# A change to a kernel

A Trainium2 kernel in raw Bass. Each change is traced through the code before it is run; then its result is given, and at the end why.

## The inputs

From the reference program:

~~~python
kernel_name = 'mk_lm_tower_d1_tok_ids768_r4_644d17'
~~~

The reference program's inputs, by name, type and shape:

~~~text
x: int32 [32, 256]
L0_tok_embedding: float32 [8000, 192]
L0_tok_pos_enc: float32 [256, 192]
L0_tok_ln_g: float32 [4, 192]
L0_tok_ln_b: float32 [4, 192]
L0_tok_Win: float32 [4, 384, 192]
L0_tok_b_in: float32 [4, 384]
L0_tok_convw: float32 [4, 192, 4]
L0_tok_convb: float32 [4, 192]
L0_tok_Wd: float32 [4, 192, 192]
L0_tok_bd: float32 [4, 192]
L0_tok_WB: float32 [4, 192, 192]
L0_tok_bB: float32 [4, 192]
L0_tok_WC: float32 [4, 192, 192]
L0_tok_bC: float32 [4, 192]
L0_tok_Wout: float32 [4, 192, 192]
L0_tok_bout: float32 [4, 192]
L0_attn_wq: float32 [192, 192]
L0_attn_bq: float32 [192]
L0_attn_wk: float32 [192, 192]
L0_attn_bk: float32 [192]
L0_attn_wv: float32 [192, 192]
L0_attn_bv: float32 [192]
L0_attn_wo: float32 [192, 192]
L0_attn_bo: float32 [192]
L0_ffn_weight_t: int8 [192, 192]
L0_ffn_bias: float32 [192]
~~~

## The kernel

This version passes the check below. Parts that the changes do not touch are left out, as marked.

~~~python
from contextlib import ExitStack
import numpy as np
import concourse.bass as bass
from concourse import mybir
F32 = mybir.dt.float32
I32 = mybir.dt.int32
U32 = mybir.dt.uint32
BF16 = mybir.dt.bfloat16
ALU = mybir.AluOpType
ACT = mybir.ActivationFunctionType
AX = mybir.AxisListType.X
P = 128
D = 192
HI, LO = 128, 64
S = 256
CT = 4
NV = 12
(V_G, V_B, V_BU, V_BV, V_W0, V_W1, V_W2, V_W3, V_CB, V_BD, V_BB, V_BC) = range(NV)
UV_H, UV_L, UV_V, UV_COLS = 0, 128, 256, 384
# ... lines 20 to 23 left out
R = 4
# ... lines 25 to 34 left out
def build(nc, tokens, embedding, pos_enc, w_uv_d, w_z_d, w_o_d, gain_d, vec_d, bout, w_qkv_d, b_qkv_d, w_out_d,
          b_out_d, w_ffn_d, b_ffn_d, rope_d, out):
    L = w_uv_d.shape[1]
# ... lines 38 to 41 left out
    FIRST, BUFFERS = 10, 4
    with ExitStack() as ctx:
# ... lines 44 to 47 left out
        def sem(name):
            return ctx.enter_context(nc.semaphore(name))
        vec = sb("vec", [P, L, 2, NV])
        gain = sb("gain", [P, L, 3, 2])
# ... lines 52 to 74 left out
        emb = rows_memory.enter_context(nc.sbuf_tensor("emb", [P, BUFFERS, CT * D], F32))
        raw_qkv = emb[:, 0:3, 0:3 * D]
        layers_memory = ctx.enter_context(ExitStack())
        def sa(name, shape, dt=F32):
            return layers_memory.enter_context(nc.sbuf_tensor(name, shape, dt))
        raw_uv = sa("raw_uv", [P, 3, UV_COLS])
        raw_z = sa("raw_z", [P, 2, Z_COLS])
        gain_rows = sa("gain_rows", [P, 2, P])
        sums = sa("sums", [P, 2, UV_COLS])
# ... lines 84 to 89 stand in the diff
        w_z_rest = sa("w_z_rest", [P, 2, 2, Z_COLS], F32R)
        ucr_h = sa("ucr_h", [P, 2, 2 * S], F32R)
        ucr_l = sa("ucr_l", [P, 2, 2 * S], F32R)
        ucr_r = sa("ucr_r", [P, 2, 2 * S], F32R)
        w_o = sa("w_o", [P, L, 2, D])
        stats = sa("stats", [P, CT, 6])
        mv = sa("mv", [P, CT, 2])
        lnt = sa("lnt", [P, 3, CT])
        rstd = sa("rstd", [P, 2, CT])
        u_h = sa("u_h", [P, 2, S + 3])
        u_l = sa("u_l", [P, S + 3])
        uc_h = sa("uc_h", [P, 2, 2, S])
        uc_l = sa("uc_l", [P, 2, S])
        sv_h = sa("sv_h", [P, 2, 2 * S])
        sv_l = sa("sv_l", [P, 2, S])
        dc_h = sa("dc_h", [P, 2, 2, S])
        dc_l = sa("dc_l", [P, 2, S])
        inp_h = sa("inp_h", [P, 2, S])
        inp_l = sa("inp_l", [P, S])
        hs_h = sa("hs_h", [P, 2, S])
        hs_l = sa("hs_l", [P, S])
        cb_l = sa("cb_l", [P, 2, S])
        hc_h = sa("hc_h", [P, 2 * S])
        hc_l = sa("hc_l", [P, S])
        ysb = sa("ysb", [P, 2, CT])
# ... lines 115 to 141 left out
        (B_UH, B_ZH, B_BH, B_BL, B_VH, B_UVL, B_ZCL, B_CH) = [banks[i // 2][:, i % 2, :] for i in range(8)]
# ... lines 143 to 157 left out
        s_first = [sem(f"s_first{k}") for k in range(FIRST)]
        s_rows = [sem(f"s_rows{k}") for k in range(2)]
        s_pos = sem("s_pos")
        s_wo = sem("s_wo")
        s_bo = [sem(f"s_bo{k}") for k in range(2)]
        s_layer = [sem(f"s_layer{l}") for l in range(L)]
        gain_spread = sem("gain_spread")
        sums_step = sem("sums_step")
        sums_ready = sem("sums_ready")
# ... lines 167 to 172 stand in the diff
        qkv_means = sem("qkv_means")
        qkv_centred = sem("qkv_centred")
        qkv_rounded = sem("qkv_rounded")
        qkv_split = sem("qkv_split")
        stats_done = sem("stats_done")
        var_ready = sem("var_ready")
        ln_step = sem("ln_step")
        rstd_ready = sem("rstd_ready")
        xs_rounded = sem("xs_rounded")
# ... lines 182 to 222 left out
        def half(b):
            return slice(b * LO, (b + 1) * LO)
# ... lines 225 to 242 left out
                            l * NCH + base - lag + 2 * j, l, base - lag + 2 * j, (base - lag) % 2), l, None)
                for m in range(l * NCH + last, (l + 1) * NCH):
                    step(lambda lag, m=m: item(m - lag), l, m - l * NCH)
            for m in range(ITEMS, ITEMS + 3):
                step(lambda lag, m=m: item(m - lag), L, m - ITEMS)
        def item(n):
            return (n, n // NCH, n % NCH, n % 2) if 0 <= n < ITEMS else None
        def first_of_layer(it):
            return isinstance(it[0], int) and it[2] == 0
# ... lines 252 to 258 stand in the diff
        def prepared(l, k, place):
            return l + 1 if k == place + (PREP_LATER if l == 0 else 0) and l + 1 < L else None
        SEQ = NT // 2
        LEAD2 = 10
        EARLY = 2
        def steps2(eng, step):
            for m in range(EARLY, LEAD2):
                step(lambda lag, m=m: m if lag is None else seq(m - lag))
            with eng.Fori(0, (SEQ - LEAD2) // 2) as j:
# ... lines 268 to 276 left out
        B_W, B_S, B_ST, B_OT, B_OT2 = (B_VH, B_UVL), (B_BH, B_BL), (B_UH, B_ZH), B_ZCL, B_CH
# ... lines 278 to 288 left out
        def _(sp):
            sp.dma_start(tok_i[:], tokens).then_inc(s_tok, 16)
            sp.dma_start(pos[:], pos_enc.rearrange("(h p) d -> p h d", p=P)).then_inc(s_pos, 16)
            sp.dma_start(gain[:], gain_d).then_inc(s_w, 16)
            sp.dma_start(vec[:], vec_d).then_inc(s_w, 16)
            def layer_loads(l):
                wait(sp, w_split, 4 * l)
                sp.dma_start(raw_uv[:], w_uv_d[:, l]).then_inc(s_layer[l], 16)
# ... lines 297 to 310 left out
            for k, (lo, hi) in enumerate(((0, P), (P, D))):
# ... lines 312 to 344 left out
        def _(pool):
# ... lines 346 to 350 left out
            def fetch(n):
# ... lines 352 to 355 left out
                for k in range(CT):
# ... lines 357 to 362 left out
                    else:
                        nc.gpsimd.indirect_dma_start(out=x[:, row * D:(row + 1) * D], out_offset=None, in_=embedding,
                                                     in_offset=of_row, compute_op=ALU.add).then_inc(s_rows[s], 16)
            for k, value in enumerate((EPS, -0.5, 1.5)):
                nc.gpsimd.memset(const[:, k, :], value).then_inc(s_zero, 1)
            def split_weights(l):
                s = l % 2
                pool.wait_ge(w_rounded, 5 * (l + 1))
                for k in range(2):
                    nc.gpsimd.tensor_tensor(w_uv_rest[:, s, k, :], raw_uv[:, k, :], w_uv[:, s, k, :].bitcast(F32),
                                            ALU.subtract).then_inc(w_split, 1)
                for k in range(2):
                    nc.gpsimd.tensor_tensor(w_z_rest[:, s, k, :], raw_z[:, k, :], w_z[:, s, k, :].bitcast(F32),
                                            ALU.subtract).then_inc(w_split, 1)
            def weight_sums(l):
                pool.wait_ge(means_done, l)
                pool.wait_ge(s_layer[l], W_LAYER)
                for j in range(2):
                    nc.gpsimd.tensor_tensor(sums[:, j, :], raw_uv[:, 0, :],
                                            gain[:, l, 0, j:j + 1].broadcast_to([P, UV_COLS]), ALU.mult
                                            ).then_inc(sums_step, 1)
                    nc.gpsimd.tensor_tensor(sums_low[:, j, :], raw_uv[0:LO, 1, :],
                                            gain[0:LO, l, 1, j:j + 1].broadcast_to([LO, UV_COLS]), ALU.mult
                                            ).then_inc(sums_step, 1)
                for j in range(2):
# ... lines 388 to 393 stand in the diff
                    return
                n, l, c, s = it
                ve, y, a = lnt[:, 0, :], lnt[:, 1, :], lnt[:, 2, :]
                wait(pool, var_ready, n + 1)
                wait(pool, xs_ready, n - 1)
                nc.gpsimd.tensor_tensor(ve, mv[:, :, 1], const[:, 0, :], ALU.add).then_inc(ln_step, 1)
                wait(pool, ln_step, LN * n + 1)
                nc.gpsimd.tensor_tensor(y, ve, const[:, 1, :], ALU.pow).then_inc(ln_step, 1)
                wait(pool, ln_step, LN * n + 2)
                nc.gpsimd.tensor_tensor(a, y, y, ALU.mult).then_inc(ln_step, 1)
                wait(pool, ln_step, LN * n + 3)
                nc.gpsimd.tensor_tensor(a, a, ve, ALU.mult).then_inc(ln_step, 1)
                wait(pool, ln_step, LN * n + 4)
                nc.gpsimd.tensor_tensor(a, a, const[:, 1, :], ALU.mult).then_inc(ln_step, 1)
                wait(pool, ln_step, LN * n + 5)
                nc.gpsimd.tensor_tensor(a, a, const[:, 2, :], ALU.add).then_inc(ln_step, 1)
                wait(pool, ln_step, LN * n + 6)
                nc.gpsimd.tensor_tensor(rstd[:, s, :], y, a, ALU.mult).then_inc(rstd_ready, 1)
            def bias_rows(it, prompt):
# ... lines 413 to 419 left out
                rows = x[:, bass.ds(c * CT * D, CT * D)].rearrange("p (k d) -> p k d", d=D)
                nc.gpsimd.tensor_tensor(rows, rows, bo_row[:, l, :][:, None, :].broadcast_to([P, CT, D]),
                                        ALU.add).then_inc(x_biased, 1)
# ... lines 423 to 430 left out
            def add_rows(n, bias, sem_):
                r = x[:, bass.ds(n * 2 * D, 2 * D)].rearrange("p (k d) -> p k d", d=D)
                nc.gpsimd.tensor_tensor(r, r, bias[:][:, None, :].broadcast_to([P, 2, D]), ALU.add).then_inc(sem_, 1)
            def inverse_deviation2(m):
# ... lines 435 to 440 left out
                nc.gpsimd.tensor_tensor(ve, mv2[:, :, 1], const[:, 0, :], ALU.add).then_inc(ln2_step, 1)
# ... lines 442 to 444 left out
                nc.gpsimd.tensor_tensor(a, y, y, ALU.mult).then_inc(ln2_step, 1)
                wait(pool, ln2_step, LN * m + 3)
                nc.gpsimd.tensor_tensor(a, a, ve, ALU.mult).then_inc(ln2_step, 1)
                wait(pool, ln2_step, LN * m + 4)
                nc.gpsimd.tensor_tensor(a, a, const[:, 1, :], ALU.mult).then_inc(ln2_step, 1)
                wait(pool, ln2_step, LN * m + 5)
                nc.gpsimd.tensor_tensor(a, a, const[:, 2, :], ALU.add).then_inc(ln2_step, 1)
                wait(pool, ln2_step, LN * m + 6)
                nc.gpsimd.tensor_tensor(rstd2[:], y, a, ALU.mult).then_inc(rstd2_ready, 1)
# ... lines 454 to 457 left out
            def round_rows2(it):
# ... lines 459 to 461 left out
                nc.gpsimd.tensor_tensor(xs1[:, s, :, 0:D], x[:, bass.ds(n * 2 * D, 2 * D)].rearrange("p (k d) -> p k d", d=D),
                                        rstd2[:, 0:2][:, :, None].broadcast_to([P, 2, D]), ALU.mult
                                        ).then_inc(xs1_rounded, 1)
            def rotate(it, t):
# ... lines 466 to 469 left out
                for i in range(2):
                    nc.gpsimd.tensor_tensor(rot[:, 0, :, i, :], w[:, :, 1 - i, :],
                                            rope[:, 1, t, i, :][:, None, :].broadcast_to([P, 2 * H, R]), ALU.mult)
                nc.gpsimd.tensor_tensor(rot[:, 1], w,
                                        rope[:, 0, t][:, None, :, :].broadcast_to([P, 2 * H, 2, R]),
                                        ALU.mult).then_inc(roped, 1)
                wait(pool, roped, 4 * n + 2 * t + 1)
                nc.gpsimd.tensor_tensor(w, rot[:, 0], rot[:, 1], ALU.add).then_inc(roped, 1)
            def low_parts(s, t):
                for o, at_ in ((0, DH), (1, 2 * DH)):
                    last = nc.gpsimd.tensor_tensor(
                        parts[:, s, t, o, :, at_:at_ + DH],
                        qk_rows[:, s, t, o * D:(o + 1) * D].rearrange("p (h d) -> p h d", d=DH),
                        parts[:, s, t, o, :, 0:DH].bitcast(F32), ALU.subtract)
# ... lines 484 to 490 left out
            def step(at, l, k):
# ... lines 492 to 500 left out
                    if k == NCH - 3:
                        bias_rows(at(1), True)
                    if k == NCH - 2:
                        bias_rows(at(1), True)
                        bias_rows(at(0), True)
                    if k == NCH - 1:
                        bias_rows(at(0), True)
                else:
                    inverse_deviation(at(-1))
# ... lines 510 to 515 stand in the diff
                    inverse_deviation2(0)
                    rounded_there(0, seq(0))
                    round_rows2(seq(0))
                    pool.wait_ge(s_w2, W2_ALL)
                elif l == L and k == 1:
                    pool.wait_ge(xn1_ready, 1)
                    add_rows(0, b_out, x1_biased)
                    inverse_deviation2(1)
                    rounded_there(1, seq(1))
# ... lines 525 to 535 left out
            def step2(at):
# ... lines 537 to 542 left out
                if it is not None:
# ... lines 544 to 546 left out
                    nc.gpsimd.tensor_tensor(
                        v_aug[:, s, :, :, 0:DH], v_rows[:, s].rearrange("p k (h d) -> p k h d", d=DH),
                        b_qkv[:, 2 * D:3 * D].rearrange("p (h d) -> p h d", d=DH)[:, None].broadcast_to([P, 2, H, DH]),
                        ALU.add).then_inc(v_placed, 1)
# ... lines 551 to 572 left out
        def _(pe):
# ... lines 574 to 578 left out
            def means(l):
                pe.wait_ge(s_layer[l], W_LAYER)
                pe.wait_ge(gain_spread, 2)
                nc.tensor.matmul(B_VH[:, 0:UV_COLS], gain_rows[:, 0, :], raw_uv[:, 0, :], start=True, stop=False)
                nc.tensor.matmul(B_VH[:, 0:UV_COLS], gain_rows[0:LO, 1, :], raw_uv[0:LO, 1, :], start=False, stop=True)
                for g in range(3):
                    c = slice(g * P, (g + 1) * P)
                    o = B_VH[:, UV_COLS + g:UV_COLS + g + 1]
                    nc.tensor.matmul(o, raw_uv[:, 0, c], gain[:, l, 0, 1:2], start=True, stop=False)
                    last = nc.tensor.matmul(o, raw_uv[0:LO, 1, c], gain[0:LO, l, 1, 1:2], start=False, stop=True)
                last.then_inc(means_done, 1)
            def means_of_sums(l):
                pe.wait_ge(mean_spread, 1)
                pe.wait_ge(sums_ready, 2 * l)
                nc.tensor.matmul(B_ZCL[:, 0:UV_COLS], gain_rows[:, 0, :], sums[:, 0, :], start=True, stop=True)
                for g in range(3):
                    last = nc.tensor.matmul(B_ZCL[:, UV_COLS + g:UV_COLS + g + 1], sums[:, 1, g * P:(g + 1) * P],
                                            ones[:, 0:1], start=True, stop=True)
                last.then_inc(means_done, 1)
            def uv_product(l, col, out):
                c, s = slice(col, col + HI), l % 2
                passes = ((w_uv[:, s, 0, c], ht[0]), (w_uv[:, s, 1, c], ht[1]), (w_uv[:, s, 2, c], ht[2]),
                          (w_uv_rest[:, s, 0, c], ht[0]), (w_uv_rest[:, s, 1, c], ht[1]))
                for k, (w, r) in enumerate(passes):
                    last = nc.tensor.matmul(out[:], w, r[:], start=(k == 0), stop=(k == len(passes) - 1))
                return last
            def z_product(l, col, b, out):
                c, s = slice(col, col + HI), l % 2
                passes = ((w_z[:, s, 0, c], ucr_h), (w_z[:, s, 1, c], ucr_l), (w_z[:, s, 0, c], ucr_r),
                          (w_z_rest[:, s, 0, c], ucr_h), (w_z_rest[:, s, 1, c], ucr_l))
                for k, (w, r) in enumerate(passes):
                    last = nc.tensor.matmul(out[:], w, r[:, b, :], start=(k == 0), stop=(k == len(passes) - 1))
                return last
            def full_passes(l, col, s, q, out, last):
                c, w_s = slice(col, col + HI), l % 2
                passes = ((w_z[:, w_s, 0, c], ucr_h), (w_z[:, w_s, 1, c], ucr_l), (w_z[:, w_s, 0, c], ucr_r),
                          (w_z_rest[:, w_s, 0, c], ucr_h))
                for k, (w, r) in enumerate(passes):
                    done = nc.tensor.matmul(out, w, r[:, s, q], start=False, stop=last and k == len(passes) - 1,
                                            skip_group_check=True)
                return done
# ... lines 620 to 623 left out
            def seq_of(bank, b):
                return bank[:, b * S:(b + 1) * S]
            def low_passes(it, part):
# ... lines 627 to 629 left out
                if part == 0:
# ... lines 631 to 633 left out
                elif part == 1:
# ... lines 635 to 641 left out
            def uv(it):
                if it is None:
                    return
                n, l, c, s = it
                if first_of_layer(it):
                    pe.wait_ge(w_split, 4 * l + 2)
                wait(pe, ht_ready, n + 1)
                wait(pe, sv_l_ready, n)
                uv_product(l, UV_L, B_UVL).then_inc(ul_done, 1)
                wait(pe, sv_ready, n)
# ... lines 652 to 658 stand in the diff
                if first_of_layer(it):
                    pe.wait_ge(w_split, 4 * (l + 1))
                wait(pe, uc_ready, n + 1)
# ... lines 662 to 670 stand in the diff
                    return
                n, l, c, s = it
                wait(pe, xs_ready, n + 1)
                wait(pe, inp_step, 2 * (n - 2))
                for g in range(3):
                    if g == 2:
                        wait(pe, hc_step, 2 * (n - 2) - 1)
                    for k in range(CT):
                        last = nc.tensor.transpose(B_T[g][:, k * P:(k + 1) * P].bitcast(F32R),
                                                   xs[:, k, g * P:(g + 1) * P], identr[:])
                last.then_inc(t_done, 1)
            def rows(it, beside):
                if it is None:
                    for part in range(3):
                        low_passes(beside, part)
# ... lines 686 to 695 left out
                def high(k):
                    return slice(k * P, (k + 1) * P)
                def low(k):
                    return slice((k % 2) * P, (k % 2 + 1) * P)
                for k in range(CT):
                    if k == 2:
                        wait(pe, dh_ready, ahead(n, 2))
                    nc.tensor.matmul(out(k, False), sv_h[:, s, high(k)], w_o[:, l, 0, :], start=(k % 2 == 0), stop=False,
                                     skip_group_check=True)
                wait(pe, hc_step, 2 * (n + 1))
                for k in range(CT):
                    nc.tensor.matmul(out(k, True), hc_h[:, high(k)], ones[:, 0:1], start=False, stop=False,
                                     skip_group_check=True)
                low_passes(beside, 0)
                for k in (0, 2, 1, 3):
                    nc.tensor.matmul(out(k, False), sv_l[half(k // 2), s, low(k)], w_o[half(k // 2), l, 1, :],
                                     start=False, stop=True, skip_group_check=True)
                low_passes(beside, 1)
                for k in (0, 2, 1, 3):
                    last = nc.tensor.matmul(out(k, True), hc_l[half(k // 2), low(k)], ones[half(k // 2), 0:1],
# ... lines 716 to 718 left out
            def b_c(it):
# ... lines 720 to 722 left out
                both = slice(0, 2 * S)
                full_passes(l, B_H, s, both, B_BH[:], True)
                full_passes(l, B_LOW[0], s, slice(0, S), B_BL[:, 0:S], False)
                full_passes(l, B_LOW[1], s, slice(S, 2 * S), B_BL[:, 0:S], True).then_inc(b_done, 1)
                full_passes(l, C_H, s, both, B_CH[:], True).then_inc(c_done, 1)
            def qkv_mean(part):
                lo, hi = QKV_COLS[part]
                pe.wait_ge(s_w2, W2_ALL)
                pe.wait_ge(mean_spread, 1)
                nc.tensor.matmul(B_ZCL[:, 0:hi - lo], gain_rows[:, 0, :], raw_qkv[:, 0, lo:hi], start=True, stop=False)
                nc.tensor.matmul(B_ZCL[:, 0:hi - lo], gain_rows[0:LO, 1, :], raw_qkv[0:LO, 1, lo:hi], start=False,
                                 stop=True).then_inc(qkv_means, 1)
            means(0)
            def rows_turned(src, dst, idn):
                for k in range(2):
                    nc.tensor.transpose(dst[:, k * P:(k + 1) * P], src[:, k, 0:HI], idn)
                for k in range(2):
                    last = nc.tensor.transpose(dst[0:LO, S + k * P:S + (k + 1) * P], src[:, k, HI:D], idn)
                return last
            def both_rows_times(turned, w, cols, dst):
# ... lines 743 to 745 left out
                for k in range(2):
                    last = nc.tensor.matmul(dst[:, k * D:(k + 1) * D], turned[0:LO, S + k * P:S + (k + 1) * P],
                                            w[0:LO, 1, cols], start=False, stop=True, skip_group_check=True)
# ... lines 749 to 760 left out
            def scores(it, g):
# ... lines 762 to 766 left out
                for t in range(2):
                    for j in range(2):
                        q = slice(HS * j, HS * j + HS)
# ... lines 770 to 772 left out
            def scores_t(m, it, g):
# ... lines 774 to 784 left out
                for t in range(2):
                    for j in range(2):
                        q = slice(HS * j, HS * j + HS)
# ... lines 788 to 790 left out
            def values(it, p):
# ... lines 792 to 798 left out
                bank, c = ((B_OT, 0), (B_OT, S), (B_OT2, 0))[p]
                for t in range(2):
                    for h in range(4):
                        last = nc.tensor.matmul(bank[32 * h:32 * h + 32, c:c + S], v_aug[:, s, t, 4 * p + h, :],
# ... lines 803 to 815 left out
            def turn_x1(it, second):
# ... lines 817 to 820 left out
                for k, (t_, g_) in enumerate(X1_PARTS[4:] if second else X1_PARTS[:4]):
# ... lines 822 to 824 left out
            def qkv_product(t_, cols, dst):
                passes = ((0, w_qkv[:, 0, cols]), (1, w_qkv[:, 1, cols]), (2, w_qkv[:, 2, cols]),
                          (0, w_qkv_rest[:, 0, cols]), (1, w_qkv_rest[:, 1, cols]))
                for k, (g_, w) in enumerate(passes):
                    last = nc.tensor.matmul(dst, h1_t[:, t_, g_, :], w, start=(k == 0), stop=(k == len(passes) - 1))
                return last
            def project_qk(it, t):
# ... lines 832 to 835 left out
                qkv_product(t, slice(0, 2 * D), B_QK[t][:, 0:2 * D]).then_inc(qk_done, 1)
            def project_v(it):
# ... lines 838 to 840 left out
                for t in range(2):
                    last = qkv_product(t, slice(2 * D, 3 * D), B_V[:, t * D:(t + 1) * D])
# ... lines 843 to 858 left out
            def project_o(it):
# ... lines 860 to 863 left out
                both_rows_times(or_t, w_out, slice(0, D), B_WO).then_inc(wo_done, 1)
# ... lines 865 to 870 left out
            def feed_forward(it):
                if it is None:
                    return
                n, s = it
                wait(pe, xt_saved, n + 1)
                both_rows_times(xq_t, w_ffn, slice(0, D), B_FF).then_inc(ff_done, 1)
            def emptied(at, lag, sem_, count, add):
                it = at(lag)
                if it is not None:
                    wait(pe, sem_, count * it[0] + add)
            def step(at, l, k):
                first = l == L and k == 2
# ... lines 883 to 889 stand in the diff
                    pe.wait_ge(sv_ready, ITEMS)
                    turn_x1(seq(0), False)
                    turn_x1(seq(0), True)
                rows(at(4), at(3))
                if first:
                    project_qk(seq(0), 0)
                b_c(at(3))
                if first:
                    project_qk(seq(0), 1)
# ... lines 899 to 905 left out
                if (to := prepared(l, k, PREP_MEANS)) is not None:
                    wait(pe, decay_ready, at(3)[0] + 1)
                    means_of_sums(to)
            steps(pe, step)
            def step2(at):
# ... lines 911 to 913 left out
                if early:
                    rows(item(ITEMS - 1), None)
# ... lines 916 to 972 left out
        def _(act):
            act.wait_ge(s_ident, 2)
            act.activation(table[:], ident[:, 0:1], ACT.Sigmoid)
            act.activation(identr[:], ident[:], ACT.Identity).then_inc(s_identr, 1)
            act.wait_ge(s_w, 32)
            act.wait_ge(s_pad, 2)
            act.wait_ge(s_nbd, 1)
            def round_weights(l):
                s = l % 2
                wait(act, c_done, (l - 1) * NCH)
                act.wait_ge(s_layer[l], W_LAYER)
# ... lines 984 to 989 stand in the diff
                return vec[:, l, part, which:which + 1]
            def save_u(it, part):
                if it is None:
                    return
                n, l, c, s = it
                if part:
                    wait(act, ul_done, n + 1)
                    wait(act, taps, 6 * n)
                    for b in range(2):
                        last = act.activation(u_l[half(b), 3:3 + S], B_UVL[0:LO, b * S:(b + 1) * S], ACT.Identity,
                                              bias=v(l, 1, V_BU)[0:LO])
                    last.then_inc(u_saved, 1)
                else:
                    wait(act, uh_done, n + 1)
                    wait(act, taps, 6 * n - 1)
                    act.activation(u_h[:, :, 3:3 + S], B_UH[:].rearrange("p (b t) -> p b t", b=2), ACT.Identity,
                                   bias=v(l, 0, V_BU)).then_inc(u_saved, 1)
            def first_tap(it, part):
# ... lines 1008 to 1010 left out
                if part:
                    wait(act, uc_ready, n - 1)
                    wait(act, inp_step, 2 * (n - 1))
                    for b in range(2):
                        last = act.activation(uc_l[half(b), s], B_UVL[0:LO, b * S:(b + 1) * S], ACT.Identity,
                                              scale=v(l, 1, V_W3)[0:LO], bias=v(l, 1, V_CB)[0:LO])
                    last.then_inc(tap_first_l, 1)
                else:
                    act.activation(uc_h[:, s], B_UH[:].rearrange("p (b t) -> p b t", b=2), ACT.Identity,
                                   scale=v(l, 0, V_W3), bias=v(l, 0, V_CB)).then_inc(tap_first_h, 1)
            def decay(it):
# ... lines 1022 to 1029 left out
                for b in range(2):
                    act.activation(dc_l[half(b), s], B_ZCL[0:LO, b * S:(b + 1) * S], ACT.Sigmoid, scale=-1.0,
                                   bias=v(l, 1, V_BD)[0:LO])
            def save_c(it):
# ... lines 1034 to 1037 left out
                for b in range(2):
                    last = act.activation(cb_l[half(b), s], B_ZCL[LO:P, b * S:(b + 1) * S], ACT.Identity,
                                          bias=v(l, 1, V_BC)[LO:P])
                last.then_inc(decay_ready, 1)
            def save_turned(it):
# ... lines 1043 to 1047 left out
                for g in range(3):
                    last = act.activation(ht[g][:], B_T[g][:], ACT.Identity)
                last.then_inc(ht_ready, 1)
            def round_rows(it):
# ... lines 1052 to 1056 left out
                for k in range(CT):
                    last = act.activation(xs[:, k, 0:D], x[:, tile_of(c, k)], ACT.Identity, scale=rstd[:, s, k:k + 1])
                last.then_inc(xs_rounded, 1)
            def round_uc(it):
# ... lines 1061 to 1065 left out
                for b in range(2):
                    last = act.activation(ucr_l[half(b), s, b * S:(b + 1) * S], uc_l[half(b), s], ACT.Identity)
                last.then_inc(uc_rounded, 1)
                wait(act, taps, 6 * n + 6)
                act.activation(ucr_h[:, s, :], uc_h[:, s].rearrange("p b t -> p (b t)"), ACT.Identity
                               ).then_inc(uc_rounded, 1)
            def gates(it):
# ... lines 1073 to 1077 left out
                for b in range(2):
                    last = act.activation(sv_l[half(b), s, :], B_UVL[LO:P, b * S:(b + 1) * S], ACT.Sigmoid,
                                          bias=v(l, 1, V_BV)[LO:P])
                last.then_inc(sv_l_ready, 1)
                act.activation(sv_h[:, s, :], B_VH[:], ACT.Sigmoid, bias=v(l, 0, V_BV)).then_inc(sv_ready, 1)
            round_weights(0)
            round_rows(item(0))
            def turned(src, dst, t_sem, n, done):
                wait(act, t_sem, n + 1)
                act.activation(dst[:, 0:S], src[:, 0:S], ACT.Identity)
                act.activation(dst[0:LO, S:2 * S], src[0:LO, S:2 * S], ACT.Identity).then_inc(done, 1)
            def save_x1(n, second):
                wait(act, t1_done, 2 * n + (2 if second else 1))
                parts_ = h1_t[:].rearrange("p t g r -> p (t g r)")
                act.activation(parts_[:, 4 * P:6 * P] if second else parts_[:, 0:4 * P],
                               B_H2[:, S:2 * S] if second else B_H1[:], ACT.Identity).then_inc(h1_ready, 1)
# ... lines 1094 to 1102 left out
            def save_heads(it, g):
# ... lines 1104 to 1108 left out
                act.activation(q_t[:, s, g, :], B_HEADS[g][:, 0:S], ACT.Identity)
                act.activation(k_t[:, s, g, :], B_HEADS[g][:, S:2 * S], ACT.Identity).then_inc(tr_saved, 1)
            def high_parts(it, t):
# ... lines 1112 to 1116 left out
                for o, at_ in ((0, (0, 2 * DH)), (1, (0, DH))):
                    for a_ in at_:
                        last = act.activation(parts[:, s, t, o, :, a_:a_ + DH],
                                              qk_rows[:, s, t, o * D:(o + 1) * D].rearrange("p (h d) -> p h d", d=DH),
                                              ACT.Identity)
                last.then_inc(hi_ready, 1)
            def save_max(it):
                if it is None:
                    return
                n, s = it
                wait(act, mt_done, n + 1)
                wait(act, mt_placed[s], 16 * (n - s))
                act.activation(mx_t[:, s, :], B_MT[0:H, 0:S], ACT.Identity, scale=-1.0).then_inc(mt_saved, 1)
            def save_o(it):
                if it is None:
                    return
                n, s = it
# ... lines 1134 to 1140 stand in the diff
                first_tap(at(2), 0)
                decay(at(3))
                save_turned(at(1))
                if l == 0 and k is not None and k <= OPENING:
                    save_c(at(3))
                    gates(at(2))
                    round_uc(at(2))
                    if k > 0:
                        round_rows(at(0))
# ... lines 1150 to 1154 left out
                if (to := prepared(l, k, PREP_ROUND)) is not None:
                    round_weights(to)
                if l == L - 1 and k == QKV_ROUND:
                    act.wait_ge(qkv_centred, 6)
                    for p in range(3):
                        act.activation(w_qkv[:, p, :], raw_qkv[:, p, :], ACT.Identity).then_inc(qkv_rounded, 1)
                if l == L and k == 0:
                    act.wait_ge(s_w2, W2_ALL)
                    act.activation(w_ffn[:, 0, :], w_ffn_words[:, 0, :].bitcast(I8), ACT.Identity)
                    act.activation(w_ffn[0:LO, 1, :], w_ffn_words[0:LO, 1, :].bitcast(I8), ACT.Identity)
                    act.activation(identb[:], ident[:], ACT.Identity).then_inc(s_identb, 1)
# ... lines 1166 to 1200 left out
        def _(dve):
# ... lines 1202 to 1206 left out
            nc.vector.tensor_scalar(tok_n[:], tok_f[:], 0.0, float(V), ALU.is_lt, ALU.mult).then_inc(s_tokstep, 1)
            dve.wait_ge(s_tokstep, 2)
            nc.vector.tensor_tensor(tok_f[:], tok_f[:], tok_n[:], ALU.add).then_inc(s_tokstep, 1)
            dve.wait_ge(s_tokstep, 3)
            nc.vector.tensor_scalar(tok_n[:], tok_f[:], 0.0, float(V - 1), ALU.max, ALU.min).then_inc(s_tokstep, 1)
            dve.wait_ge(s_tokT, 1)
            nc.vector.tensor_copy(idx[:], B_ZH[:, 0:NT]).then_inc(s_idx, 1)
            dve.wait_ge(s_w, 32)
            nc.vector.tensor_scalar(vec[:, :, :, V_BD], vec[:, :, :, V_BD], -1.0, None, ALU.mult).then_inc(s_nbd, 1)
            def v(l, part, which):
                return vec[:, l, part, which:which + 1]
            def spread_gain():
# ... lines 1219 to 1227 stand in the diff
                                                   op1=ALU.subtract).then_inc(w_centred, 1)
                whole, low, high = slice(0, P), slice(0, LO), slice(LO, P)
                for part, which, rows, g in ((0, V_BU, whole, 0), (1, V_BU, low, 1), (1, V_BV, high, 1),
                                             (0, V_BV, whole, 2)):
                    b = v(l, part, which)[rows]
                    last = nc.vector.tensor_tensor(b, b, bank[rows, UV_COLS + g:UV_COLS + g + 1], ALU.add)
                last.then_inc(w_biased, 1)
                dve.wait_ge(w_biased, 2 * l + 1)
                for part, rows in ((0, whole), (1, low)):
                    b = v(l, part, V_CB)[rows]
                    last = nc.vector.scalar_tensor_tensor(out=b, in0=v(l, part, V_BU)[rows], scalar=v(l, part, V_W3)[rows],
                                                          in1=b, op0=ALU.mult, op1=ALU.add)
                last.then_inc(w_biased, 1)
            def split_uv():
                dve.wait_ge(w_rounded, 5)
                for k in range(2):
                    nc.vector.tensor_tensor(w_uv_rest[:, 0, k, :], raw_uv[:, k, :], w_uv[:, 0, k, :].bitcast(F32),
                                            ALU.subtract).then_inc(w_split, 1)
            def split_z():
                for k in range(2):
                    nc.vector.tensor_tensor(w_z_rest[:, 0, k, :], raw_z[:, k, :], w_z[:, 0, k, :].bitcast(F32),
                                            ALU.subtract).then_inc(w_split, 1)
            def centre_qkv(part):
                lo, hi = QKV_COLS[part]
                dve.wait_ge(qkv_means, part + 1)
                for p in range(3):
                    nc.vector.tensor_tensor(raw_qkv[:, p, lo:hi], raw_qkv[:, p, lo:hi], B_ZCL[:, 0:hi - lo],
                                            ALU.subtract).then_inc(qkv_centred, 1)
            def split_qkv():
                dve.wait_ge(qkv_rounded, 3)
                for p in range(2):
                    nc.vector.tensor_tensor(w_qkv_rest[:, p, :], raw_qkv[:, p, :], w_qkv[:, p, :].bitcast(F32),
                                            ALU.subtract).then_inc(qkv_split, 1)
# ... lines 1261 to 1290 left out
            def rest_of_rows(it):
# ... lines 1292 to 1295 left out
                for k in range(CT):
                    last = nc.vector.scalar_tensor_tensor(out=xs[:, k, D:2 * D], in0=x[:, tile_of(c, k)],
                                                          scalar=rstd[:, s, k:k + 1], in1=xs[:, k, 0:D].bitcast(F32),
                                                          op0=ALU.mult, op1=ALU.subtract)
                last.then_inc(xs_ready, 1)
            def other_taps(it, ks):
# ... lines 1302 to 1304 left out
                for k in ks:
                    for part in (1, 0):
                        if k == 0:
                            wait(dve, tap_first_l if part else tap_first_h, n + 1)
                        else:
                            wait(dve, taps, 6 * n + 2 * (k - 1) + 2 - part)
                        uk = u_l[:, k:k + S] if part else u_h[:, :, k:k + S]
                        uc = uc_l[:, s] if part else uc_h[:, s]
                        nc.vector.scalar_tensor_tensor(out=uc, in0=uk, scalar=v(l, part, V_W0 + k), in1=uc,
                                                       op0=ALU.mult, op1=ALU.add).then_inc(taps, 1)
            def rest_of_uc(it, part):
# ... lines 1316 to 1318 left out
                wait(dve, uc_rounded, 2 * n + 2 - part)
                if part == 0:
                    nc.vector.tensor_tensor(ucr_r[:, s, :], uc_h[:, s].rearrange("p b t -> p (b t)"),
                                            ucr_h[:, s, :].bitcast(F32), ALU.subtract).then_inc(uc_ready, 1)
                else:
                    for b in range(2):
                        q = slice(b * S, (b + 1) * S)
                        nc.vector.tensor_tensor(ucr_l[half(1 - b), s, q], uc_l[half(b), s],
                                                ucr_l[half(b), s, q].bitcast(F32), ALU.subtract)
# ... lines 1328 to 1333 left out
            def recurrence_products(it):
# ... lines 1335 to 1338 left out
                nc.vector.scalar_tensor_tensor(out=inp_h[:], in0=B_BH[:].rearrange("p (b t) -> p b t", b=2),
                                               scalar=v(l, 0, V_BB), in1=uc_h[:, s], op0=ALU.add,
                                               op1=ALU.mult).then_inc(inp_step, 1)
                nc.vector.scalar_tensor_tensor(out=inp_l[:], in0=B_BL[:, 0:S], scalar=v(l, 1, V_BB), in1=uc_l[:, s],
                                               op0=ALU.add, op1=ALU.mult).then_inc(inp_step, 1)
            def recurrence_scan(it):
# ... lines 1345 to 1350 left out
                for b in range(2):
                    last = nc.vector.tensor_tensor_scan(out=hs_h[:, b, :], data0=dc_h[:, s, b, :], data1=inp_h[:, b, :],
                                                        initial=0.0, op0=ALU.mult, op1=ALU.add)
                last.then_inc(scan_step, 1)
            def recurrence_rest(it):
# ... lines 1356 to 1359 left out
                nc.vector.tensor_tensor_scan(out=hs_l[:], data0=dc_l[:, s], data1=inp_l[:], initial=0.0,
                                             op0=ALU.mult, op1=ALU.add).then_inc(scan_step, 1)
# ... lines 1362 to 1364 left out
                nc.vector.scalar_tensor_tensor(out=hc_h[:], in0=B_CH[:], scalar=v(l, 0, V_BC),
                                               in1=hs_h[:].rearrange("p b t -> p (b t)"), op0=ALU.add,
                                               op1=ALU.mult).then_inc(hc_step, 1)
                wait(dve, scan_step, 2 * n + 2)
                nc.vector.tensor_tensor(hc_l[:], cb_l[:, s], hs_l[:], ALU.mult).then_inc(hc_step, 1)
# ... lines 1370 to 1377 left out
            def residual(it):
# ... lines 1379 to 1383 left out
                for k in (2, 3, 0, 1):
                    xt = x[:, tile_of(c, k)]
                    last = nc.vector.scalar_tensor_tensor(out=xt, in0=B_O[k // 2][:, (k % 2) * D:(k % 2 + 1) * D],
                                                          scalar=ysb[:, s, k:k + 1], in1=xt, op0=ALU.mult, op1=ALU.add)
# ... lines 1388 to 1390 left out
            def place(n):
                dve.wait_ge(s_first[n], 16 * CT)
                rows = emb[:, n, :].rearrange("p (b d) -> p b d", b=2) if n < BUFFERS else items_of(x, n)
                nc.vector.tensor_tensor(items_of(x, n), rows, positions, ALU.add).then_inc(x_placed, 1)
# ... lines 1395 to 1402 left out
            centre_weights(0)
# ... lines 1404 to 1419 left out
            def norm_rows(m, it, k0, dst, done):
# ... lines 1421 to 1424 left out
                for k in range(2):
                    last = nc.vector.tensor_scalar(dst[:, k, :], x[:, rows_of(n, k)], mv2[:, k0 + k, 0:1],
                                                   rstd2[:, k0 + k:k0 + k + 1], ALU.subtract, ALU.mult)
                last.then_inc(done, 1)
            def rest_of_rows2(m, it):
# ... lines 1430 to 1433 left out
                for k in range(2):
                    last = nc.vector.scalar_tensor_tensor(out=xs1[:, s, k, D:2 * D], in0=x[:, rows_of(n, k)],
                                                          scalar=rstd2[:, k:k + 1], in1=xs1[:, s, k, 0:D].bitcast(F32),
                                                          op0=ALU.mult, op1=ALU.subtract)
# ... lines 1438 to 1446 left out
            def save_qk(it, t):
# ... lines 1448 to 1452 left out
                nc.vector.tensor_tensor(qk_rows[:, s, t, :], B_QK[t][:, 0:2 * D], b_qkv[:, 0:2 * D], ALU.add
# ... lines 1454 to 1461 left out
            def normalise(it, t):
# ... lines 1463 to 1470 left out
                nc.vector.tensor_tensor(o_rows[:, t, :].rearrange("p (h d) -> p h d", d=DH), o[:, :, 0:DH],
                                        o_sum[:, t, :][:, :, None].broadcast_to([P, H, DH]), ALU.mult
                                        ).then_inc(o_ready, 1)
            def add_attention(it):
# ... lines 1475 to 1480 left out
                nc.vector.tensor_tensor(r, B_WO[:, 0:2 * D], r, ALU.add).then_inc(x1_ready, 1)
            def quantise(it, k):
# ... lines 1483 to 1485 left out
                if k == 0:
                    wait(dve, xn2_ready, n + 1)
                    nc.vector.tensor_scalar(xn2[:], xn2[:], 50.0, ROUND, ALU.mult, ALU.add).then_inc(q_step, 1)
# ... lines 1489 to 1492 left out
                else:
                    wait(dve, q_step, 2 * n + 2)
                    wait(dve, xt_done, n)
                    nc.vector.tensor_scalar(xq[:], xn2[:], ROUND, None, ALU.subtract).then_inc(xq_ready, 1)
            def finish(it):
# ... lines 1498 to 1503 left out
                nc.vector.scalar_tensor_tensor(out=y_out[:, s].rearrange("p k d -> p (k d)"), in0=B_FF[:, 0:2 * D],
                                               scalar=EFF, in1=x[:, bass.ds(n * 2 * D, 2 * D)], op0=ALU.mult,
                                               op1=ALU.add).then_inc(y_ready, 1)
            def norm_early(m):
                dve.wait_ge(x_updated, ITEMS - NCH + 1)
                dve.wait_ge(var2_ready, m + 1)
                norm_statistics(seq(m), None)
                dve.wait_ge(stats2_done, m + 1)
                wait(dve, rstd2_ready, m)
                wait(dve, xn1_ready, m)
# ... lines 1514 to 1521 stand in the diff
                    if k == 0:
                        nc.vector.memset(gain_rows[:], 1.0 / D).then_inc(mean_spread, 1)
                        measure(2)
                    other_taps(at(2), (0, 1, 2))
                    save_y(at(4))
                    residual(at(4))
                    rest_of_uc(at(2), 1)
                    rest_of_uc(at(2), 0)
                    if k == OPENING:
# ... lines 1531 to 1627 left out
def kernel(**inputs):
# ... lines 1629 to 1634 left out
    def columns(m, order):
        mats = [m[k][:, :HI] if high else m[k][:, HI:] for k, high in order]
# ... lines 1637 to 1640 left out
    uv = _np.stack([uv[:HI], _np.concatenate([uv[HI:], uv[:LO]], axis=0), uv[LO:]], axis=2)
# ... lines 1642 to 1647 left out
    ln = _np.stack([ln[:HI], _np.concatenate([ln[HI:], ln[:LO]], axis=0), ln[LO:]], axis=2)
    qkv = _np.concatenate([g["L0_attn_wq"], g["L0_attn_wk"], g["L0_attn_wv"]], axis=0).T
    qkv = _np.stack([qkv[:HI], _np.concatenate([qkv[HI:], qkv[:LO]], axis=0), qkv[LO:]], axis=1)
    b_in, cw = g["L0_tok_b_in"], g["L0_tok_convw"]
    vec = _np.stack([g["L0_tok_ln_g"], g["L0_tok_ln_b"], b_in[:, :D], b_in[:, D:], cw[:, :, 0], cw[:, :, 1],
                     cw[:, :, 2], cw[:, :, 3], g["L0_tok_convb"], g["L0_tok_bd"], g["L0_tok_bB"], g["L0_tok_bC"]],
                    axis=-1).transpose(1, 0, 2)
    vec = _np.stack([vec[:HI], _np.concatenate([vec[HI:], vec[HI:]], axis=0)], axis=2)
    arrays = {
        "tokens_dram": tokens, "embedding_dram": g["L0_tok_embedding"], "pos_dram": g["L0_tok_pos_enc"],
        "w_uv_dram": uv, "w_z_dram": z, "w_o_dram": wo, "gain_dram": ln, "vec_dram": vec, "bout_dram": g["L0_tok_bout"],
# ... lines 1659 to 1671 left out
~~~

## The check

Each version is built for the chip and then run in the instruction-level simulator with its race detector on. The run must end, and the outputs must be finite and agree with the reference within bounds. A version can fail by a data race, a semaphore race, a deadlock, NaN or inf, wrong values, a read of memory that it has not written, or a refusal by the build. The simulator fills memory that was never written with NaN and refuses most reads of bytes that still belong to an earlier tile.

## Change 1, to the kernel above

~~~diff
--- before.py
+++ after.py
@@ -84,6 +84,8 @@
         sums_low = sa("sums_low", [LO, 2, UV_COLS])
         w_uv = sa("w_uv", [P, 2, 3, UV_COLS], F32R)
         w_uv_rest = sa("w_uv_rest", [P, 2, 2, UV_COLS], F32R)
+        mean_rows = sa("mean_rows", [P, UV_COLS + 3])
+        vec_new = sa("vec_new", [P, 2])
         xs = sa("xs", [P, CT, 2 * D], F32R)
         ht = [sa(f"ht_{k}", [P, 2 * S], F32R) for k in range(3)]
         w_z = sa("w_z", [P, 2, 2, Z_COLS], F32R)
@@ -167,6 +169,8 @@
         means_done = sem("means_done")
         w_centred = sem("w_centred")
         w_biased = sem("w_biased")
+        means_saved = sem("means_saved")
+        vec_step = sem("vec_step")
         w_rounded = sem("w_rounded")
         w_split = sem("w_split")
         mean_spread = sem("mean_spread")
@@ -252,7 +256,7 @@
         def ahead(n, k):
             return min(n + k, ITEMS) if isinstance(n, int) else n + k
         OPENING = 5
-        PREP_SUMS, PREP_MEANS, PREP_CENTRE, PREP_ROUND, PREP_SPLIT = 2, 3, 4, 5, 5
+        PREP_SUMS, PREP_MEANS, PREP_SAVE, PREP_CENTRE, PREP_ROUND, PREP_SPLIT = 1, 2, 3, (3, 4, 5), 5, 5
         PREP_LATER = 10
         QKV_MEANS, QKV_CENTRE, QKV_ROUND, QKV_SPLIT = (3, 4), (4, 5), 14, 15
         QKV_COLS = ((0, 2 * D), (2 * D, 3 * D))
@@ -388,6 +392,28 @@
                     pool.wait_ge(sums_step, 4 * (l - 1) + 2 * (j + 1))
                     nc.gpsimd.tensor_tensor(sums[0:LO, j, :], sums[0:LO, j, :], sums_low[:, j, :], ALU.add
                                             ).then_inc(sums_ready, 1)
+            def bias_vectors(l):
+                def v(part, which):
+                    return vec[:, l, part, which:which + 1]
+                STEPS = 7
+                done = STEPS * (l - 1)
+                pool.wait_ge(means_saved, l)
+                for part, which, g in ((0, V_BU, 0), (1, V_BU, 1), (1, V_BV, 1), (0, V_BV, 2)):
+                    nc.gpsimd.tensor_tensor(v(part, which), v(part, which), mean_rows[:, UV_COLS + g:UV_COLS + g + 1],
+                                            ALU.add).then_inc(vec_step, 1)
+                    done += 1
+                    pool.wait_ge(vec_step, done)
+                for part in range(2):
+                    nc.gpsimd.tensor_tensor(vec_new[:, part:part + 1], v(part, V_BU), v(part, V_W3), ALU.mult
+                                            ).then_inc(vec_step, 1)
+                    done += 1
+                    pool.wait_ge(vec_step, done)
+                for part in range(2):
+                    nc.gpsimd.tensor_tensor(v(part, V_CB), v(part, V_CB), vec_new[:, part:part + 1], ALU.add
+                                            ).then_inc(w_biased if part else vec_step, 1)
+                    if not part:
+                        done += 1
+                        pool.wait_ge(vec_step, done)
             LN = 6
             def inverse_deviation(it):
                 if it is None:
@@ -510,6 +536,8 @@
                     bias_rows(at(0), True)
                 if (to := prepared(l, k, PREP_SUMS)) is not None:
                     weight_sums(to)
+                if (to := prepared(l, k, PREP_SAVE)) is not None:
+                    bias_vectors(to)
                 if (to := prepared(l, k, PREP_SPLIT)) is not None:
                     split_weights(to)
                 if l == L and k == 0:
@@ -652,7 +680,7 @@
                 uv_product(l, UV_V, B_VH).then_inc(uv_done, 1)
                 wait(pe, x_updated, n - 2)
                 uv_product(l, UV_H, B_UH).then_inc(uh_done, 1)
-            def z_c(it, centred):
+            def z_c(it, saved):
                 if it is None:
                     return
                 n, l, c, s = it
@@ -662,9 +690,8 @@
                 wait(pe, x_updated, n - 1)
                 z_product(l, Z_H, s, B_ZH).then_inc(zh_done, 1)
                 wait(pe, decay_ready, n)
-                if centred is not None:
-                    pe.wait_ge(w_centred, 3 * (centred + 1))
-                    pe.wait_ge(w_biased, 2 * centred + 1)
+                if saved is not None:
+                    pe.wait_ge(means_saved, saved)
                 z_product(l, Z_LC, s, B_ZCL).then_inc(z_done, 1)
             def transposes(it):
                 if it is None:
@@ -883,7 +910,7 @@
                 uv(at(2))
                 if l == L - 1 and k in QKV_CENTRE:
                     pe.wait_ge(qkv_centred, 3 * (QKV_CENTRE.index(k) + 1))
-                z_c(at(3), prepared(l, k, PREP_CENTRE))
+                z_c(at(3), prepared(l, k, PREP_SAVE))
                 transposes(at(1))
                 if first:
                     pe.wait_ge(qkv_split, 2)
@@ -984,6 +1011,7 @@
                 for k in range(2):
                     act.activation(w_z[:, s, k, :], raw_z[:, k, :], ACT.Identity).then_inc(w_rounded, 1)
                 act.wait_ge(w_centred, 3 * (l + 1))
+                act.wait_ge(w_biased, 2 + l)
                 for k in range(3):
                     act.activation(w_uv[:, s, k, :], raw_uv[:, k, :], ACT.Identity).then_inc(w_rounded, 1)
             def v(l, part, which):
@@ -1134,7 +1162,14 @@
                 wait(act, av_done, 3 * (n + 1))
                 act.activation(o_t[:, 0:2 * S], B_OT[:], ACT.Identity)
                 act.activation(o_t[:, 2 * S:3 * S], B_OT2[:, 0:S], ACT.Identity).then_inc(ot_saved, 1)
+            def save_means(l):
+                act.wait_ge(w_centred, 3 * l)
+                act.wait_ge(w_biased, 1 + l)
+                act.wait_ge(means_done, l + 1)
+                act.activation(mean_rows[:], B_ZCL[:, 0:UV_COLS + 3], ACT.Identity).then_inc(means_saved, 1)
             def step(at, l, k):
+                if (to := prepared(l, k, PREP_SAVE)) is not None:
+                    save_means(to)
                 save_u(at(2), 1)
                 first_tap(at(2), 1)
                 save_u(at(2), 0)
@@ -1219,9 +1254,14 @@
                 for k in range(2):
                     nc.vector.tensor_scalar(gain_rows[:, k, :], gain[:, 0, k, 0:1].broadcast_to([P, P]), 1.0 / D, None,
                                             ALU.mult).then_inc(gain_spread, 1)
+            def centre_part(l, k):
+                dve.wait_ge(means_saved, l)
+                nc.vector.scalar_tensor_tensor(out=raw_uv[:, k, :], in0=raw_uv[:, k, :], scalar=gain[:, l, k, 0:1],
+                                               in1=mean_rows[:, 0:UV_COLS], op0=ALU.mult,
+                                               op1=ALU.subtract).then_inc(w_centred, 1)
             def centre_weights(l):
                 dve.wait_ge(means_done, l + 1)
-                bank = B_VH if l == 0 else B_ZCL
+                bank = B_VH
                 for k in range(3):
                     nc.vector.scalar_tensor_tensor(out=raw_uv[:, k, :], in0=raw_uv[:, k, :], scalar=gain[:, l, k, 0:1],
                                                    in1=bank[:, 0:UV_COLS], op0=ALU.mult,
@@ -1514,8 +1554,9 @@
                 norm_variances(seq(m), None)
             def step(at, l, k):
                 early = l == L and k is not None
-                if (to := prepared(l, k, PREP_CENTRE)) is not None:
-                    centre_weights(to)
+                for part, place_ in enumerate(PREP_CENTRE):
+                    if (to := prepared(l, k, place_)) is not None:
+                        centre_part(to, part)
                 if l == L - 1 and k in QKV_CENTRE:
                     centre_qkv(QKV_CENTRE.index(k))
                 if l == 0 and k is not None and k <= OPENING:
~~~

### Trace

1. The hunks in diff order.
 - Adds SBUF tensors `mean_rows` [128, 387] and `vec_new` [128, 2].
 - Adds semaphores `means_saved` and `vec_step`.
 - Moves sums to place 1, means to 2, save to 3, centring to (3, 4, 5). Round and split stay at 5.
 - Adds Pool `bias_vectors`: reads `mean_rows`, writes `vec` and `vec_new`, increments `vec_step` and `w_biased`.
 - Calls it on Pool at `PREP_SAVE`.
 - `z_c` drops its `w_centred` and `w_biased` waits for `means_saved`, and is called with `PREP_SAVE`.
 - `round_weights` also waits for `w_biased >= 2 + l`.
 - ACT `save_means` copies `B_ZCL` to `mean_rows` at the start of a step.
 - DVE gains `centre_part`; `centre_weights` is fixed on `B_VH`.
 - The DVE step calls `centre_part` at three places.

2. Places. `prepared` adds 10 in layer 0, so layer 1 is prepared at k = 11 (sums), 12 (means), 13 (save, bias, part 0), 14 (part 1), 15 (part 2, round, split). From layer 1 on the places are 1, 2, 3, 4, 5. Is k = 11 passed as a number rather than None by `steps`? The dynamic loop's bounds are in left-out lines, so this stays unseen. Place 1 in later layers is an early step, but its unrolling rests on the same lines.

3. `w_biased`. Layer 0: DVE `centre_weights(0)` gives 1 and 2; its inner wait is 2*0+1 = 1. Pool adds one per later layer: 3 for l = 1, 4 for l = 2. `round_weights(l)` waits 2, 3, 4 for l = 0, 1, 2. `save_means(l)` waits 1 + l, so 2 for l = 1 and 3 for l = 2. All counts agree. Two engines now increment this semaphore: can Pool's increment meet a wait meant for DVE? Pool first passes `pool.wait_ge(means_saved, l)`, and ACT signals that only after `w_biased >= 2`. The increments are therefore ordered.

4. `vec_step`. Per layer there are four adds, two products and one add for part 0, which is 7 = `STEPS`. The part 1 add increments `w_biased` instead. For l = 1, `done` runs 0 to 7; for l = 2 it starts at 7 and ends at 14. Each wait follows its own increment on Pool, so dependent Pool instructions are separated by completion waits.

5. `w_centred`. Layer 0 gives 3. The three `centre_part` calls give 6 after l = 1 and 9 after l = 2. `save_means(l)` waits 3*l, `round_weights(l)` waits 3*(l+1). `means_saved` is 1 for l = 1 and l for each later layer, which matches the waits in Pool, DVE and PE. Could it run ahead to l + 1? ACT would first need `w_centred >= 3*(l+1)` and `w_biased >= 2+l`, so both consumers of l have finished.

6. `B_ZCL`. PE waits `wait(pe, decay_ready, at(3)[0] + 1)` before `means_of_sums`, so ACT's earlier reads, ended by `save_c`, are complete. ACT waits `means_done >= l + 1`, reads columns 0 to 386, and increments `means_saved`. `z_c` waits for that before writing `B_ZCL` at the save place. The removed waits protected DVE's reads of this bank, which for l >= 1 no longer exist. Layer 0 uses `B_VH`, whose first later PE write follows `w_split >= 2`, a split ordered after rounding. Rounding now also waits for the bias reads. The QKV means use `B_ZCL` only in layer L-1, where `l + 1 < L` is false. No two engines meet in the bank.

7. `mean_rows`. ACT writes all 387 columns before anyone is released. DVE reads 0:384; Pool reads 384, 385, 386. Overwriting for the next layer waits on both readers as in step 5. The first 384 columns hold the same mean on each partition, because `gain_rows` is spread across its columns. Reading them as `in1` is equal to the former bank read.

8. `raw_uv`. Is a part centred while Pool still reads it in `weight_sums`? The chain is Pool `sums_step`, `sums_ready`, PE `means_done`, ACT `means_saved`, DVE. For l >= 1 PE reads `sums`, not `raw_uv`. The next DMA into `raw_uv` waits `w_split >= 4*l`, after rounding and hence after all three parts. At layer 1 place 1, `weight_sums(2)` waits for a DMA that needs `w_split >= 8`, raised by Pool at layer 0 place 15. The producer is earlier on Pool. Where SP issues that load is left out.

9. Partition coverage. The old code added V_BU part 1 on rows 0:64 and V_BV part 1 on rows 64:128; the new code adds both on all 128. Does any reader see the additional rows? `save_u` uses `v(l, 1, V_BU)[0:LO]`, `first_tap` uses V_CB `[0:LO]`, `gates` uses V_BV `[LO:P]`. The other halves of those columns have no printed reader. V_CB becomes CB + BU*W3 with BU already updated, as before, through `vec_new`.

10. `vec` ordering. The load and DVE's V_BD negation precede Pool through ACT's `s_w` and `s_nbd` waits and `means_saved`. The layer's ACT readers follow `round_weights`, which waits for `w_biased`. DVE reads V_W0 to V_W2, V_BB and V_BC, bytes that Pool does not write. `vec_new` is rewritten only after the next `means_saved`, which follows the last read.

11. Cycles. ACT blocks at the start of the save step until PE has ended the previous step. PE there needs `sums_ready` from Pool one step earlier, and `decay_ready` from ACT's previous step. DVE's `centre_part` and Pool's `bias_vectors` then need only ACT's first instruction of the step. `round_weights` two steps later needs Pool place 3 and DVE part 2, issued at the start of DVE's step at place 5, in front of that step's other work. For layer 0, ACT's new wait for 2 follows PE `means(0)` and DVE work that needs nothing after `round_weights(0)`. No loop of waits closes.

12. Legality. ACT may read PSUM; Pool touches SBUF only, consistent with the Trainium skill's "PSUM — Partial Sum Buffer", which bars GpSimd from PSUM. DVE's two SBUF tensors both start at partition 0. Mult and add on Pool occur with fp32 operands of equal shape. Growth is 1548 + 8 bytes per partition, and the total cannot be formed from the printed lines.

13. Weighing. The riskiest new access is ACT's read of `B_ZCL` between two PE writes; `pe.wait_ge(means_saved, saved)` closes it, and `w_centred`/`w_biased` close the reuse of `mean_rows`. What remains open is whether layer 0's k = 11 is an unrolled step; if it were not, `sums_ready` would never arrive. No printed line shows that fault, so the forecast is a pass.

Verdict before the run: it passes the check (chance of passing: 80 in 100).

### Result

The version passed the check. It also gave the right result on a Trainium2 chip.

## Why change 1 passed

A near version failed with a data race:

~~~text
RaceCondition: Serialization hazard (Pool instruction with Q7 core 4 reading SBUF partitions 64-79 then Pool instruction with Q7 core 0 reading SBUF partitions 64-79): the earlier instruction completes at semaphore $125 >= 192 and engine Pool has only waited for $125 >= 128 when the current instruction issues; two Q7 cores both reading, or both writing, the same 16 SBUF partitions at the same time can corrupt data and hang the Pool engine (seen on trn2 hardware). Make the Pool engine wait for the earlier instruction's completion before it issues the current one.
Earlier instruction:
[cut]
~~~

From that version to this one:

~~~diff
--- before.py
+++ after.py
@@ -399,20 +399,16 @@
                 done = STEPS * (l - 1)
                 pool.wait_ge(means_saved, l)
-                whole, low, high = slice(0, P), slice(0, LO), slice(LO, P)
-                for part, which, rows, g in ((0, V_BU, whole, 0), (1, V_BU, low, 1), (1, V_BV, high, 1),
-                                             (0, V_BV, whole, 2)):
-                    b = v(part, which)[rows]
-                    nc.gpsimd.tensor_tensor(b, b, mean_rows[rows, UV_COLS + g:UV_COLS + g + 1], ALU.add
+                for part, which, g in ((0, V_BU, 0), (1, V_BU, 1), (1, V_BV, 1), (0, V_BV, 2)):
+                    nc.gpsimd.tensor_tensor(v(part, which), v(part, which), mean_rows[:, UV_COLS + g:UV_COLS + g + 1],
+                                            ALU.add).then_inc(vec_step, 1)
+                    done += 1
+                    pool.wait_ge(vec_step, done)
+                for part in range(2):
+                    nc.gpsimd.tensor_tensor(vec_new[:, part:part + 1], v(part, V_BU), v(part, V_W3), ALU.mult
                                             ).then_inc(vec_step, 1)
                     done += 1
                     pool.wait_ge(vec_step, done)
-                for part, rows in ((0, whole), (1, low)):
-                    nc.gpsimd.tensor_tensor(vec_new[rows, part:part + 1], v(part, V_BU)[rows], v(part, V_W3)[rows],
-                                            ALU.mult).then_inc(vec_step, 1)
-                    done += 1
-                    pool.wait_ge(vec_step, done)
-                for part, rows in ((0, whole), (1, low)):
-                    b = v(part, V_CB)[rows]
-                    nc.gpsimd.tensor_tensor(b, b, vec_new[rows, part:part + 1], ALU.add
+                for part in range(2):
+                    nc.gpsimd.tensor_tensor(v(part, V_CB), v(part, V_CB), vec_new[:, part:part + 1], ALU.add
                                             ).then_inc(w_biased if part else vec_step, 1)
                     if not part:
~~~

The place most easily broken is the second-half bias on Pool. The near version adds it on `high = slice(LO, P)`, an operand starting at partition 64. By the message's rule, an operand starting at 64 has core 0 on partitions 64-79, while a full operand starting at 0 has core 4 there. Nothing in Pool's own order keeps the two cores apart: Pool had waited only for `$125 >= 128`, and the earlier instruction completes at 192. The later one is the `(1, V_BV, high, 1)` add: of the instructions that the diff changes, only its operands start at 64, and without it the check passes. The earlier one is cut, so it is not identified. The `vec_step` waits cover the chain inside `bias_vectors`, so the earlier one likely precedes it.

The passing line is `for part, which, g in ((0, V_BU, 0), (1, V_BU, 1), (1, V_BV, 1), (0, V_BV, 2)):`, with full columns throughout. Every operand of `bias_vectors` starts at 0, so each core stays on its own 16 partitions.

The widened rows cost nothing in value: outside `bias_vectors`, printed readers take `[0:LO]` of part 1's V_BU and V_CB, and `[LO:P]` of V_BV. Bank and buffer reuse hold through `pe.wait_ge(means_saved, saved)` and the `w_centred` and `w_biased` waits. The simulator and the chip both ran the passing version; no chip run of the near version is shown.

The trace in hindsight. The forecast was right. Steps 5, 6 and 9 decided it: reuse of `mean_rows`, the `B_ZCL` handover, and the unused halves of the widened columns. Step 9's "no printed reader" passes over `bias_vectors` itself, whose product reads all 128 rows of part 1's V_BU and whose last add reads all rows of V_CB; those results reach only rows that no other printed line reads. The omission is in steps 4 and 12: they check dependent Pool instructions and operand legality, but never which Q7 core reads which partitions, so step 9 sees the full-row form as a question of values alone. Step 2 rested on the left-out bounds in `steps`, and step 8 on where SP issues the load; the pass settles both for this input, as it does the space total left open in step 12.

To carry over. When small vector work moves to Pool, note each operand's start partition: one starting at 64 beside another instruction's that starts at 0 and covers partition 64 puts different Q7 cores on the same 16 partitions, and if both are read or both written, Pool must then wait for the earlier instruction's completion (a wait or an explicit drain), or the operand must start at 0 too, as here.
